# A change to a kernel

A Trainium2 kernel in raw Bass. Each change is traced through the code before it is run; then its result is given, and at the end why.

## The inputs

From the reference program:

~~~python
kernel_name = 'mk_flamingo_gated_d1_seqx_r8_f286f3'
~~~

The reference program's inputs, by name, type and shape:

~~~text
x: float32 [2, 512, 128]
ctx_1024: float32 [2, 32, 128]
g_xattn: float32 [1]
g_ffn: float32 [1]
L0_xattn_Wq: float32 [128, 512]
L0_xattn_Wk: float32 [128, 512]
L0_xattn_Wv: float32 [128, 512]
L0_xattn_Wo: float32 [512, 128]
L0_xattn_bo: float32 [128]
L0_ffn_router_w: float32 [8, 128]
L0_ffn_w_gate: float32 [8, 128, 256]
L0_ffn_w_up: float32 [8, 128, 256]
L0_ffn_w_down: float32 [8, 256, 128]
~~~

## The kernel

This version passes the check below. Parts that the changes do not touch are left out, as marked.

~~~python
import math
from contextlib import ExitStack
import concourse.bass as bass
from concourse import mybir
P = 128
F32 = mybir.dt.float32
F32R = mybir.dt.float32r
BF16 = mybir.dt.bfloat16
U32 = mybir.dt.uint32
ALU = mybir.AluOpType
ACT = mybir.ActivationFunctionType
AX_X = mybir.AxisListType.X
def gated_cross_attention_and_top2_experts(
    nc: bass.Bass,
    x: bass.AP,
    ctx: bass.AP,
    g_xattn: bass.AP,
    g_ffn: bass.AP,
    Wq: bass.AP,
    Wk: bass.AP,
    Wv: bass.AP,
    Wo: bass.AP,
# ... lines 23 to 28 left out
):
    B, S, D = x.shape
    M = ctx.shape[1]
    HID = Wq.shape[1]
    DH = 64
    HEADS = HID // DH
    E, _, H = w_gate.shape
    T = S // P
    NT = B * T
    HC = HID // P
    HM = HEADS * M
    FC = H // P
    SCALE = DH ** -0.5
    LN_EPS = 1e-5
    GATE_EPS = 1e-10
    assert D == P and B == 2 and S == 512 and HM == 256 and E == 8 and FC == 2
    EP = 2
    ROUNDS = E // EP
    UNITS = EP * B * FC
    PAIRS = EP * B
    LAG = 2
    HEADSTART = 13
    WARM0, WARM1, WARM2, WARM3, WARM4, WARM5 = 8, 4, 4, 4, 4, 4
    LOOPS = ROUNDS - 2
    x_rows = x.rearrange("b (p t) d -> p b t d", t=T)
    out_rows = out.rearrange("b (p t) d -> p b t d", t=T)
    ctx_rows = ctx.rearrange("b m d -> (b m) d")
    Wo_rows = Wo.rearrange("(c k) n -> k c n", k=P)
    with ExitStack() as stack:
        def sb(name, shape, dt=F32):
            return stack.enter_context(nc.sbuf_tensor(name, shape, dt))
        def sem(name):
            return stack.enter_context(nc.semaphore(name))
        bank = [stack.enter_context(nc.psum_tensor(f"bank{i}", [P, 512], F32)) for i in range(8)]
        gates_dram = nc.dram_tensor("gates_dram", [E, B * S], F32, kind="Internal").ap()
        ident = sb("ident", [P, P])
# ... lines 65 to 86 left out
        u_sb = sb("u_sb", [P, B, 2, D])
# ... lines 88 to 117 left out
        gates = sb("gates", [P, NT, E])
# ... lines 119 to 129 left out
        gate_row = sb("gate_row", [P, PAIRS, S])
# ... lines 131 to 138 left out
        in_gate_row = [sem(f"in_gate_row{i}") for i in range(PAIRS)]
        gates_stored = [sem(f"gates_stored{b}") for b in range(B)]
# ... lines 141 to 149 left out
        m_made, m_out, u_made, u_out = sem("m_made"), sem("m_out"), sem("u_made"), sem("u_out")
# ... lines 151 to 158 left out
        probs_made = [sem(f"probs_made{p}") for p in range(NT // 2)]
        probsT_made, probsT_out = sem("probsT_made"), sem("probsT_out")
        attn_made, x2_made = sem("attn_made"), sem("x2_made")
        ln2, pow2, xn2_made = sem("ln2"), sem("pow2"), sem("xn2_made")
        xn2T_made, xn2_hi_made, xn2_lo_made = sem("xn2T_made"), sem("xn2_hi_made"), sem("xn2_lo_made")
        logits_made, logits_out = sem("logits_made"), sem("logits_out")
        top8_made, top8_at_made, chosen_made, gate_step, gates_made = (
            sem("top8_made"), sem("top8_at_made"), sem("chosen_made"), sem("gate_step"), sem("gates_made"))
        gate_exp_made = sem("gate_exp_made")
        gatesT_made, gatesT_out = sem("gatesT_made"), sem("gatesT_out")
        w_hi_done, w_lo_done = sem("w_hi_done"), sem("w_lo_done")
        gate_done, up_done, down_done = sem("gate_done"), sem("up_done"), sem("down_done")
        silu_done, hid_done, hid_hi_done, hid_lo_done = (
            sem("silu_done"), sem("hid_done"), sem("hid_hi_done"), sem("hid_lo_done"))
        weighted_done, acc_done = sem("weighted_done"), sem("acc_done")
        accT_made, y_made = sem("accT_made"), sem("y_made")
        gate_bank, up_bank, down_bank = bank[0:2], bank[2:4], bank[4:6]
        probsT_bank = [bank[2], bank[3], bank[6], bank[7]]
        attn_bank = [bank[4], bank[5], bank[6], bank[7]]
        logits_bank = gatesT_bank = [bank[5], bank[7]]
        def unit_of(n):
            m = n % UNITS
            return m // (EP * FC), (m // FC) % EP, m % FC
        def normalise(eng, p):
            eng.wait_ge(exp_made, 2 * p + 2)
            eng.wait_ge(inv_made, p + 1)
            if p >= 2:
                eng.wait_ge(probsT_made, p - 1)
            eng.tensor_tensor(
                probs[:, p % 2].rearrange("p t (h m) -> p (t h) m", m=M),
                expd[:, p % 2].rearrange("p t (h m) -> p (t h) m", m=M),
                row_inv[:, p % 2].unsqueeze(2).broadcast_to([P, 2 * HEADS, M]), ALU.mult).then_inc(probs_made[p], 1)
        block = stack.enter_context(nc.Block())
        @block.sync
        def _(sp):
            sp.dma_start(ctx_sb[:], ctx_rows).then_inc(in_ctx, 16)
            sp.dma_start(wq_sb[:], Wq).then_inc(in_wq, 16)
            sp.dma_start(wv_sb[:], Wv).then_inc(in_wv, 16)
            sp.dma_start(wo_sb[:], Wo_rows).then_inc(in_wo, 16)
            sp.dma_start(g_raw[:, 0:1], g_xattn.rearrange("(a n) -> a n", a=1).broadcast_to([P, 1])).then_inc(in_g, 16)
            sp.dma_start(g_raw[:, 1:2], g_ffn.rearrange("(a n) -> a n", a=1).broadcast_to([P, 1])).then_inc(in_g, 16)
            sp.dma_start(x_sb[:, 1], x_rows[:, 1]).then_inc(in_x[1], 16)
            sp.dma_start(rw_sb[:], router_w).then_inc(in_rw, 16)
            sp.dma_start(bo_sb[:], bo.rearrange("(a n) -> a n", a=1).broadcast_to([P, D])).then_inc(in_bo, 16)
            def load_gate_up(e, k):
                for i, w in enumerate((w_gate, w_up)):
                    sp.dma_start(raw_gu[:, k, i], w[bass.ds(e, 1)].rearrange("a d h -> (a d) h")).then_inc(in_gu[k], 16)
            def load_down(e, k):
                sp.dma_start(raw_d[:, k], w_down[bass.ds(e, 1)].rearrange("a (c p) d -> (a p) c d", p=P)
                             ).then_inc(in_d[k], 16)
            for k in range(EP):
                load_gate_up(k, k)
            for k in range(EP):
                load_down(k, k)
            def load_gate_row(e, q):
                half, k = q // EP, q % EP
                src = gates_dram[bass.ds(e, 1), half * S:(half + 1) * S]
                sp.dma_start(gate_row[:, q], src.broadcast_to([P, S])).then_inc(in_gate_row[q], 16)
            def pass_gates(b):
                sp.wait_ge(gatesT_out, b + 1)
                sp.dma_start(gates_dram[:, b * S:(b + 1) * S], gatesT[:, b * S:(b + 1) * S]
                             ).then_inc(gates_stored[b], 16)
                sp.wait_ge(gates_stored[b], 16)
                for k in range(EP):
                    load_gate_row(k, b * EP + k)
            def next_weights(i, r):
                sp.wait_ge(w_lo_done, r * 4 + (i + 1))
                load = load_gate_up if i < EP else load_down
                load(r * EP + (EP + i % EP), i % EP)
            def next_gate_row(q, r):
                sp.wait_ge(weighted_done, r * PAIRS + (q + 1))
                load_gate_row(r * EP + (EP + q % EP), q)
            next_weights(0, 0)
            next_weights(1, 0)
            pass_gates(0)
            next_weights(2, 0)
            next_weights(3, 0)
            pass_gates(1)
            with sp.Fori(0, LOOPS) as j:
                for q in range(PAIRS):
                    next_weights(q, j + 1)
                    next_gate_row(q, j)
            for q in range(PAIRS):
                next_gate_row(q, ROUNDS - 2)
            for b in range(B):
                sp.wait_ge(y_made, b + 1)
                sp.dma_start(out_rows[:, b], y[:, b]).then_inc(out_stored[b], 16)
            for b in range(B):
                sp.wait_ge(out_stored[b], 16)
        @block.gpsimd
        def _(pool):
            nc.gpsimd.memset(ident[:], 0.0).then_inc(zeroed, 1)
            pool.wait_ge(zeroed, 1)
            nc.gpsimd.affine_select(out=ident[:], in_=ident[:], compare_op=ALU.not_equal, fill=1.0, base=0,
                                    pattern=[[-1, P]], channel_multiplier=1).then_inc(ident_made, 1)
            nc.gpsimd.memset(center[:], -1.0 / D).then_inc(zeroed, 1)
            pool.wait_ge(zeroed, 2)
            nc.gpsimd.affine_select(out=center[:], in_=center[:], compare_op=ALU.not_equal, fill=1.0 - 1.0 / D,
                                    base=0, pattern=[[-1, P]], channel_multiplier=1).then_inc(center_made, 1)
# ... lines 258 to 263 left out
            def split_rest(raw, hi, lo, raw_in, raw_value, hi_value, free=None):
                pool.wait_ge(raw_in, raw_value)
                pool.wait_ge(w_hi_done, hi_value)
                if free:
                    pool.wait_ge(*free)
                nc.gpsimd.tensor_tensor(lo, raw, hi.bitcast(F32), ALU.subtract).then_inc(w_lo_done, 1)
            def rest_gate_up(k, i, free=None):
                split_rest(raw_gu[:, k], gu_hi[:, k], gu_lo[:, k], in_gu[k], (i + 1) * 32, i * 4 + (k + 1), free)
            def rest_down(k, i, free=None):
                split_rest(raw_d[:, k], d_hi[:, k], d_lo[:, k], in_d[k], (i + 1) * 16, i * 4 + (k + 3), free)
            def inv_std(b):
                pool.wait_ge(var1_made, b + 1)
                pool.wait_ge(const_made, 1)
                nc.gpsimd.tensor_tensor(rstd[:, b], var_eps[:, b], minus_half[:], ALU.pow).then_inc(pow1, 1)
            def add_bias(b):
                pool.wait_ge(bo_scaled, 1)
                pool.wait_ge(in_x[b], 16)
                nc.gpsimd.tensor_tensor(x_bias[:, b], x_sb[:, b],
                                        bo_sb[:].unsqueeze(1).broadcast_to([P, T, D]), ALU.add).then_inc(bias_made, 1)
            def inv_std2(b):
                pool.wait_ge(ln2, b + 1)
                nc.gpsimd.tensor_tensor(rstd2[:, b], var_eps2[:, b], minus_half[:], ALU.pow).then_inc(pow2, 1)
            def gate_exp(b):
                pool.wait_ge(const_made, 2)
                pool.wait_ge(top8_made, b + 1)
                nc.gpsimd.tensor_tensor(top2_exp[:, b, 0].rearrange("p (t k) -> p t k", k=2),
                                        inv_e[:].rearrange("p (t k) -> p t k", k=2),
                                        top8[:, b * T:(b + 1) * T, 0:2], ALU.pow).then_inc(gate_exp_made, 1)
            def add_pair(q, first=0):
                half = (q // EP) % B
                pool.wait_ge(weighted_done, first + (q + 1))
                pool.wait_ge(acc_done, first + (q + 2))
                nc.gpsimd.tensor_tensor(acc[:, half], acc[:, half], weighted[:, q % 2], ALU.add).then_inc(acc_done, 1)
            def unit(n, j):
                turn, m = n // UNITS, n % UNITS
                if m == 5:
                    rest_gate_up(0, j + (turn + 1), (up_done, j * UNITS + (n + 1)))
                if m == 7:
                    rest_gate_up(1, j + (turn + 1), (up_done, j * UNITS + (n + 1)))
                if m == 0:
                    rest_down(0, j + turn, (down_done, j * UNITS + (n - LAG)))
                if m == 2:
                    rest_down(1, j + turn, (down_done, j * UNITS + (n - LAG)))
                if n % 2 == 1:
                    add_pair((n - 5) // 2, j * PAIRS)
            inv_std(0)
            inv_std(1)
            add_bias(0)
            rest_gate_up(0, 0)
            add_bias(1)
            rest_gate_up(1, 0)
            inv_std2(0)
            normalise(pool, 2)
            rest_down(0, 0)
            normalise(pool, 3)
            gate_exp(0)
            rest_down(1, 0)
            for b in range(B):
                nc.gpsimd.memset(acc[:, b], 0.0).then_inc(acc_done, 1)
            inv_std2(1)
            gate_exp(1)
            for n in range(5, HEADSTART):
                unit(n, 0)
            with pool.Fori(0, LOOPS) as j:
                for n in range(HEADSTART, HEADSTART + UNITS):
                    unit(n, j)
            for q in range(ROUNDS * PAIRS - 4, ROUNDS * PAIRS):
                add_pair(q)
        @block.scalar
        def _(act):
            act.dma_start(wk_sb[:], Wk).then_inc(in_wk, 16)
            act.dma_start(x_sb[:, 0], x_rows[:, 0]).then_inc(in_x[0], 16)
            nc.scalar.preload_act_table(ACT.Exp)
            act.wait_ge(wqT_made, 1)
            nc.scalar.activation(wqT[:], bank[6][:], ACT.Copy).then_inc(wqT_out, 1)
            act.wait_ge(xT_made, 1)
            nc.scalar.activation(xT[:, 0:T], bank[2][:], ACT.Copy).then_inc(xT_out, 1)
            act.wait_ge(m_made, 1)
            nc.scalar.activation(m_sb[:].rearrange("p b h m -> p h b m"),
                                 bank[4][:].rearrange("p (h b m) -> p h b m", b=B, m=M), ACT.Copy).then_inc(m_out, 1)
            act.wait_ge(in_g, 32)
            nc.scalar.activation(g_tanh[:], g_raw[:], ACT.Tanh).then_inc(tanh_made, 1)
            act.wait_ge(xT_made, 2)
            nc.scalar.activation(xT[:, T:NT], bank[3][:], ACT.Copy).then_inc(xT_out, 1)
            def round_gate_up(k, i, free=None):
                act.wait_ge(in_gu[k], (i + 1) * 32)
                if free:
                    act.wait_ge(*free)
                nc.scalar.activation(gu_hi[:, k], raw_gu[:, k], ACT.Copy).then_inc(w_hi_done, 1)
            def round_down(k, i, free=None):
                act.wait_ge(in_d[k], (i + 1) * 16)
                if free:
                    act.wait_ge(*free)
                nc.scalar.activation(d_hi[:, k], raw_d[:, k], ACT.Copy).then_inc(w_hi_done, 1)
            round_gate_up(0, 0)
            def exponentials(p):
                act.wait_ge(shift_made, p + 1)
                act.wait_ge(scale1_made, p // 2 + 1)
                if p >= 2:
                    act.wait_ge(probs_made[p - 2], 1)
                for t in range(2):
                    nc.scalar.activation(expd[:, p % 2, t], shifted[:, p % 2, t], ACT.Exp,
                                         scale=rstd_scale[:, 2 * p + t:2 * p + t + 1]).then_inc(exp_made, 1)
            def probsT_copy(p):
                act.wait_ge(probsT_made, p + 1)
                if p >= 2:
                    act.wait_ge(attn_made, p - 1)
                nc.scalar.activation(probsT[:, p % 2], probsT_bank[p][:], ACT.Copy).then_inc(probsT_out, 1)
            def tokens2_round(b):
                act.wait_ge(xn2T_made, b + 1)
                nc.scalar.activation(xn2T_hi[:, b], bank[6][:], ACT.Copy).then_inc(xn2_hi_made, 1)
            exponentials(0)
            exponentials(1)
            round_gate_up(1, 0)
            round_down(0, 0)
            round_down(1, 0)
            probsT_copy(0)
            exponentials(2)
            probsT_copy(1)
            exponentials(3)
            nc.scalar.preload_act_table(ACT.Silu)
            tokens2_round(0)
            def silu(n, first=0):
                act.wait_ge(gate_done, first + (n + 1))
                if n >= 2:
                    act.wait_ge(hid_done, first + (n - 1))
                nc.scalar.activation(silu_g[:, n % 2], gate_bank[n % 2][:], ACT.Silu).then_inc(silu_done, 1)
            def hid_round(n, first=0):
                act.wait_ge(hid_done, first + (n + 1))
                if n >= 4:
                    act.wait_ge(down_done, first + (n - 3))
                nc.scalar.activation(hid_hi[:, n % 4], hid[:, n % 2], ACT.Copy).then_inc(hid_hi_done, 1)
            def unit(n, j=0, last=False):
                silu(n, j * UNITS)
                turn, m = n // UNITS, n % UNITS
                if m == 5 and not last:
                    round_gate_up(0, j + (turn + 1), (up_done, j * UNITS + (n + 1)))
                if m == 7 and not last:
                    round_gate_up(1, j + (turn + 1), (up_done, j * UNITS + (n + 1)))
                if m == 0 and n > 0:
                    round_down(0, j + turn, (down_done, j * UNITS + (n - LAG)))
                if m == 2 and n > 2:
                    round_down(1, j + turn, (down_done, j * UNITS + (n - LAG)))
                hid_round(n, j * UNITS)
            unit(0)
            probsT_copy(2)
            unit(1)
            probsT_copy(3)
            unit(2)
            unit(3)
            tokens2_round(1)
            for n in range(4, HEADSTART):
                unit(n)
            with act.Fori(0, LOOPS) as j:
                for n in range(HEADSTART, HEADSTART + UNITS):
                    unit(n, j)
            for n in range(ROUNDS * UNITS - 3, ROUNDS * UNITS):
                unit(n, last=True)
        @block.vector
        def _(dve):
            nc.vector.memset(blank[:], 0.0).then_inc(blank_made, 1)
            def statistics(b):
                dve.wait_ge(in_x[b], 16)
                for t in range(T):
                    nc.vector.bn_stats(stats[:, b * T + t], x_sb[:, b, t]).then_inc(stat1_step, 1)
                dve.wait_ge(stat1_step, 2 * T * b + T)
                for t in range(T):
                    nc.vector.bn_aggr(mean_var[:, b * T + t], stats[:, b * T + t]).then_inc(stat1_step, 1)
                dve.wait_ge(stat1_step, 2 * T * b + 2 * T)
                nc.vector.tensor_scalar(var_eps[:, b], mean_var[:, b * T:(b + 1) * T, 1], LN_EPS, None,
                                        ALU.add).then_inc(var1_made, 1)
            def exp_scale(b):
                dve.wait_ge(pow1, b + 1)
                nc.vector.tensor_scalar(rstd_scale[:, b * T:(b + 1) * T], rstd[:, b], SCALE, None,
                                        ALU.mult).then_inc(scale1_made, 1)
# ... lines 439 to 452 left out
                for k in range(2):
                    h4 = 2 * k + r
                    nc.vector.tensor_copy(v_diag[rows, :, :, k, h4 * M:(h4 + 1) * M],
                                          v[:, :, k].rearrange("p j b m -> p b j m")).then_inc(v_out, 1)
            statistics(1)
            exp_scale(0)
            dve.wait_ge(tanh_made, 1)
            dve.wait_ge(in_bo, 16)
            nc.vector.tensor_scalar(bo_sb[:], bo_sb[:], g_tanh[:, 0:1], None, ALU.mult).then_inc(bo_scaled, 1)
            def fold_out():
                dve.wait_ge(u_made, 1)
                nc.vector.tensor_copy(u_sb[:], bank[5][:]).then_inc(u_out, 1)
            def split_router():
                dve.wait_ge(rwT_made, 1)
                nc.vector.tensor_copy(rwT[:], bank[6][:, 0:E]).then_inc(rwT_out, 1)
                dve.wait_ge(rwT_out, 1)
                nc.vector.tensor_copy(rwT_parts[:, 0], rwT[:]).then_inc(rwT_out, 1)
                dve.wait_ge(rwT_out, 2)
                nc.vector.tensor_tensor(rwT_parts[:, 1], rwT[:], rwT_parts[:, 0].bitcast(F32),
                                        ALU.subtract).then_inc(rwT_out, 1)
            def shift(p):
                dve.wait_ge(scores_made, p + 1)
                sc = bank[p % 2][:].rearrange("p (h m) -> p h m", m=M)
                nc.vector.tensor_reduce(row_max[:, p % 2], sc, AX_X, ALU.max).then_inc(max_made, 1)
                dve.wait_ge(max_made, p + 1)
                if p >= 2:
                    dve.wait_ge(exp_made, 2 * p - 2)
                nc.vector.tensor_tensor(shifted[:, p % 2].rearrange("p t (h m) -> p (t h) m", m=M), sc,
                                        row_max[:, p % 2].unsqueeze(2).broadcast_to([P, 2 * HEADS, M]),
                                        ALU.subtract).then_inc(shift_made, 1)
            def sums(p):
                dve.wait_ge(exp_made, 2 * p + 2)
                nc.vector.tensor_reduce(row_sum[:, p % 2], expd[:, p % 2].rearrange("p t (h m) -> p (t h) m", m=M),
                                        AX_X, ALU.add).then_inc(sum_made, 1)
                dve.wait_ge(sum_made, p + 1)
                if p >= 2:
                    dve.wait_ge(probs_made[p - 2], 1)
                nc.vector.reciprocal(row_inv[:, p % 2], row_sum[:, p % 2]).then_inc(inv_made, 1)
            def residual(p):
                b, t = p // 2, 2 * (p % 2)
                dve.wait_ge(attn_made, p + 1)
                dve.wait_ge(bias_made, 1 + b)
                nc.vector.scalar_tensor_tensor(out=x2[:, b, t:t + 2], in0=attn_bank[p][:, 0:2 * D].rearrange("p (t d) -> p t d", t=2),
                                               scalar=g_tanh[:, 0:1], in1=x_bias[:, b, t:t + 2],
                                               op0=ALU.mult, op1=ALU.add).then_inc(x2_made, 1)
                dve.wait_ge(x2_made, p + 1)
                for i in range(2):
                    nc.vector.bn_stats(stats2[:, 2 * p + i], x2[:, b, t + i]).then_inc(stat2_step, 1)
                dve.wait_ge(stat2_step, 4 * p + 2)
                for i in range(2):
                    nc.vector.bn_aggr(mean_var2[:, 2 * p + i], stats2[:, 2 * p + i]).then_inc(stat2_step, 1)
                dve.wait_ge(stat2_step, 4 * p + 4)
            def statistics2(b):
                nc.vector.tensor_scalar(var_eps2[:, b], mean_var2[:, b * T:(b + 1) * T, 1], LN_EPS, None,
                                        ALU.add).then_inc(ln2, 1)
            def normalise2(b):
                dve.wait_ge(pow2, b + 1)
                for t in range(T):
                    nc.vector.tensor_scalar(xn2[:, b * T + t], x2[:, b, t], mean_var2[:, b * T + t, 0:1],
                                            rstd2[:, b, t:t + 1], ALU.subtract, ALU.mult).then_inc(xn2_made, 1)
            def tokens2_rest(b):
                dve.wait_ge(xn2_hi_made, b + 1)
                nc.vector.tensor_tensor(xn2T_lo[:, b], bank[6][:], xn2T_hi[:, b].bitcast(F32),
                                        ALU.subtract).then_inc(xn2_lo_made, 1)
            def sum_logits(b):
                dve.wait_ge(logits_made, b + 1)
                nc.vector.tensor_reduce(logits[:, b * T:(b + 1) * T],
                                        logits_bank[b][:, 0:T * 2 * E].rearrange("p (t w e) -> p t e w", w=2, e=E),
                                        AX_X, ALU.add).then_inc(logits_out, 1)
            def top_values(b):
                dve.wait_ge(logits_out, b + 1)
                for t in range(T):
                    top = nc.vector.max(top8[:, b * T + t], logits[:, b * T + t])
                top.then_inc(top8_made, 1)
            def top_places(b):
                dve.wait_ge(top8_made, b + 1)
                for t in range(T):
                    at = nc.vector.max_index(top8_at[:, b * T + t], top8[:, b * T + t], logits[:, b * T + t])
                at.then_inc(top8_at_made, 1)
            def mark_chosen(b):
                dve.wait_ge(const_made, 3)
                dve.wait_ge(top8_at_made, b + 1)
                nc.vector.tensor_tensor(is_chosen[:, b].rearrange("p (t k) e -> p t k e", k=2),
                                        expert_no[:].unsqueeze(1).unsqueeze(1).broadcast_to([P, T, 2, E]),
                                        top8_at[:, b * T:(b + 1) * T, 0:2].unsqueeze(3).broadcast_to([P, T, 2, E]),
                                        ALU.is_equal).then_inc(chosen_made, 1)
            def gate_values(b):
                pair = "p (t k) -> p t k"
                sig = top2_sig[:, b, 0].rearrange(pair, k=2)
                dve.wait_ge(gate_exp_made, b + 1)
                nc.vector.tensor_scalar(top2_exp[:, b, 1], top2_exp[:, b, 0], 1.0, None, ALU.add).then_inc(gate_step, 1)
                yield
                dve.wait_ge(gate_step, 6 * b + 1)
                nc.vector.reciprocal(top2_sig[:, b, 0], top2_exp[:, b, 1]).then_inc(gate_step, 1)
                yield
                dve.wait_ge(gate_step, 6 * b + 2)
                nc.vector.scalar_tensor_tensor(out=gate_sum[:, b, 0], in0=sig[:, :, 0], scalar=GATE_EPS,
                                               in1=sig[:, :, 1], op0=ALU.add, op1=ALU.add).then_inc(gate_step, 1)
                yield
                dve.wait_ge(gate_step, 6 * b + 3)
                nc.vector.reciprocal(gate_sum[:, b, 1], gate_sum[:, b, 0]).then_inc(gate_step, 1)
                yield
                dve.wait_ge(gate_step, 6 * b + 4)
                nc.vector.tensor_tensor(top2_sig[:, b, 1].rearrange(pair, k=2), sig,
                                        gate_sum[:, b, 1].unsqueeze(2).broadcast_to([P, T, 2]), ALU.mult).then_inc(gate_step, 1)
                yield
                dve.wait_ge(gate_step, 6 * b + 5)
                dve.wait_ge(chosen_made, b + 1)
                nc.vector.tensor_tensor(chosen_gate[:, b], is_chosen[:, b],
                                        top2_sig[:, b, 1].unsqueeze(2).broadcast_to([P, 2 * T, E]), ALU.mult).then_inc(gate_step, 1)
                yield
                dve.wait_ge(gate_step, 6 * b + 6)
                both = chosen_gate[:, b].rearrange("p (t k) e -> p t k e", k=2)
                nc.vector.tensor_tensor(gates[:, b * T:(b + 1) * T], both[:, :, 0], both[:, :, 1], ALU.add).then_inc(gates_made, 1)
                yield
            def gatesT_copy(b):
                dve.wait_ge(gatesT_made, b + 1)
                nc.vector.tensor_copy(gatesT[:, b * S:(b + 1) * S], gatesT_bank[b][0:E, :]).then_inc(gatesT_out, 1)
            def hidden(n, first=0):
                dve.wait_ge(silu_done, first + (n + 1))
                dve.wait_ge(up_done, first + (n + 1))
                if n >= 2:
                    dve.wait_ge(hid_lo_done, first + (n - 1))
                nc.vector.tensor_tensor(hid[:, n % 2], up_bank[n % 2][:], silu_g[:, n % 2], ALU.mult).then_inc(hid_done, 1)
            def hidden_rest(n, first=0):
                dve.wait_ge(hid_hi_done, first + (n + 1))
                nc.vector.tensor_tensor(hid_lo[:, n % 4], hid[:, n % 2], hid_hi[:, n % 4].bitcast(F32),
                                        ALU.subtract).then_inc(hid_lo_done, 1)
            def weigh(q, j=0):
                dve.wait_ge(down_done, j * UNITS + (2 * q + 2))
                dve.wait_ge(in_gate_row[q % PAIRS], (j + (q // PAIRS + 1)) * 16)
                dve.wait_ge(acc_done, j * PAIRS + (q + 1))
                nc.vector.tensor_tensor(weighted[:, q % 2], down_bank[q % 2][:], gate_row[:, q % PAIRS],
                                        ALU.mult).then_inc(weighted_done, 1)
            def unit(n, j=0):
                hidden(n, j * UNITS)
                if n % 2 == 1 and n >= 5:
                    weigh((n - 5) // 2, j)
                hidden_rest(n, j * UNITS)
            shift(0)
            shift(1)
            sums(0)
            normalise(dve, 0)
            sums(1)
            normalise(dve, 1)
            fold_out()
            exp_scale(1)
            shift(2)
            split_router()
            residual(0)
            residual(1)
            statistics2(0)
            shift(3)
            sums(2)
            normalise2(0)
            tokens2_rest(0)
            sums(3)
            values = gate_values(0)
            hidden(0)
            sum_logits(0)
            hidden_rest(0)
            top_values(0)
            hidden(1)
            top_places(0)
            residual(2)
            hidden_rest(1)
            mark_chosen(0)
            hidden(2)
            next(values)
            residual(3)
            next(values)
            statistics2(1)
            hidden_rest(2)
            next(values)
            next(values)
            hidden(3)
            next(values)
            next(values)
            normalise2(1)
            next(values)
            hidden_rest(3)
            tokens2_rest(1)
            gatesT_copy(0)
            hidden(4)
            hidden_rest(4)
            sum_logits(1)
            hidden(5)
            weigh(0)
            hidden_rest(5)
            top_values(1)
            top_places(1)
            mark_chosen(1)
            hidden(6)
            values = gate_values(1)
            next(values)
            hidden_rest(6)
            next(values)
            next(values)
            hidden(7)
            next(values)
            weigh(1)
            next(values)
            next(values)
            hidden_rest(7)
            next(values)
            hidden(8)
            hidden_rest(8)
            gatesT_copy(1)
            for n in range(9, HEADSTART):
                unit(n)
            with dve.Fori(0, LOOPS) as j:
                for n in range(HEADSTART, HEADSTART + UNITS):
                    unit(n, j)
            for n in range(ROUNDS * UNITS - 3, ROUNDS * UNITS):
                unit(n)
            for q in range(ROUNDS * PAIRS - 2, ROUNDS * PAIRS):
                weigh(q)
            for b in range(B):
                dve.wait_ge(accT_made, b + 1)
                nc.vector.scalar_tensor_tensor(out=y[:, b], in0=bank[6 + b][:].rearrange("p (t d) -> p t d", t=T),
                                               scalar=g_tanh[:, 1:2], in1=x2[:, b], op0=ALU.mult, op1=ALU.add).then_inc(y_made, 1)
        @block.tensor
        def _(pe):
            def keep_warm(times, free_bank):
                for _ in range(times):
                    nc.tensor.matmul(free_bank[:], blank[:, 0:P], blank[:], start=True, stop=True)
# ... lines 679 to 681 left out
            pe.wait_ge(in_ctx, 16)
            nc.tensor.transpose(bank[7][:, 0:B * M], ctx_sb[:], ident[0:B * M, 0:B * M]).then_inc(ctxT_made, 1)
            def project_ctx(w, w_in, bk, made):
                pe.wait_ge(w_in, 16)
                for c in range(HC):
                    mm = nc.tensor.matmul(bk[:, c * B * M:(c + 1) * B * M], w[:, c * P:(c + 1) * P], ctxT[:],
                                          start=True, stop=True)
                mm.then_inc(made, 1)
            def turn_tokens(b):
                pe.wait_ge(in_x[b], 16)
                for t in range(T):
                    mm = nc.tensor.transpose(bank[2 + b][:, t * P:(t + 1) * P], x_sb[:, b, t], ident[:])
                mm.then_inc(xT_made, 1)
            pe.wait_ge(ctxT_out, 1)
            project_ctx(wk_sb, in_wk, bank[5], k_made)
            pe.wait_ge(center_made, 1)
            pe.wait_ge(in_wq, 16)
            for c in range(HC):
                mm = nc.tensor.matmul(bank[6][:, c * D:(c + 1) * D], wq_sb[:, c * P:(c + 1) * P], center[:],
                                      start=True, stop=True)
            mm.then_inc(wqT_made, 1)
            turn_tokens(0)
            pe.wait_ge(wqT_out, 1)
# ... lines 705 to 710 left out
            turn_tokens(1)
            def fold_out():
                pe.wait_ge(v_out, 4)
                pe.wait_ge(in_wo, 16)
                for b in range(B):
                    for g in range(2):
                        for k in range(2):
                            mm = nc.tensor.matmul(bank[5][:, (2 * b + g) * D:(2 * b + g + 1) * D], v_diag[:, b, g, k],
                                                  wo_sb[:, 2 * g + k], start=(k == 0), stop=(k == 1))
                mm.then_inc(u_made, 1)
            def scores(p):
                b = p // 2
                pe.wait_ge(xT_out, b + 1)
                pe.wait_ge(m_out, 1)
                if p >= 2:
                    pe.wait_ge(shift_made, p - 1)
                for t in range(2):
                    mm = nc.tensor.matmul(bank[p % 2][:, t * HM:(t + 1) * HM], xT[:, 2 * p + t],
                                          m_sb[:, b].rearrange("p h m -> p (h m)"), start=True, stop=True)
                mm.then_inc(scores_made, 1)
            def turn_probs(p):
                pe.wait_ge(probs_made[p], 1)
                if p < 2:
                    pe.wait_ge(xT_out, p + 1)
                if p == 2:
                    pe.wait_ge(xn2_lo_made, 1)
                for t in range(2):
                    for g in range(2):
                        at = (2 * t + g) * P
                        mm = nc.tensor.transpose(probsT_bank[p][:, at:at + P], probs[:, p % 2, t, g * P:(g + 1) * P], ident[:])
                mm.then_inc(probsT_made, 1)
            def attention(p):
                b = p // 2
                pe.wait_ge(probsT_out, p + 1)
                pe.wait_ge(u_out, 1)
                for t in range(2):
                    for g in range(2):
                        mm = nc.tensor.matmul(attn_bank[p][:, t * D:(t + 1) * D], probsT[:, p % 2, t, g],
                                              u_sb[:, b, g], start=(g == 0), stop=(g == 1))
                mm.then_inc(attn_made, 1)
            def turn_tokens2(b):
                pe.wait_ge(xn2_made, T * (b + 1))
                for t in range(T):
                    mm = nc.tensor.transpose(bank[6][:, t * P:(t + 1) * P], xn2[:, b * T + t], ident[:])
                mm.then_inc(xn2T_made, 1)
            def route(b):
                pe.wait_ge(rwT_out, 3)
                pe.wait_ge(xn2_lo_made, b + 1)
                pe.wait_ge(x2_made, 2 * b + 2)
                for t in range(T):
                    for i, xt in enumerate((xn2T_hi, xn2T_lo)):
                        mm = nc.tensor.matmul(logits_bank[b][:, t * 2 * E:(t + 1) * 2 * E], xt[:, b, t * P:(t + 1) * P],
                                              rwT_parts[:].rearrange("p w e -> p (w e)"), start=(i == 0), stop=(i == 1))
                mm.then_inc(logits_made, 1)
            def turn_gates(b):
                pe.wait_ge(gates_made, b + 1)
                pe.wait_ge(logits_out, b + 1)
                for t in range(T):
                    mm = nc.tensor.transpose(gatesT_bank[b][0:E, t * P:(t + 1) * P], gates[:, b * T + t], ident[:])
                mm.then_inc(gatesT_made, 1)
            scores(0)
            scores(1)
            fold_out()
            keep_warm(WARM1, bank[7])
            pe.wait_ge(in_rw, 16)
            nc.tensor.transpose(bank[6][:, 0:E], rw_sb[:], ident[0:E, 0:E]).then_inc(rwT_made, 1)
            turn_probs(0)
            keep_warm(WARM2, bank[7])
            attention(0)
            turn_probs(1)
            scores(2)
            attention(1)
            scores(3)
            keep_warm(WARM3, bank[7])
            pe.wait_ge(rwT_out, 1)
            turn_tokens2(0)
            keep_warm(WARM4, bank[7])
            def gate_up(n, j=0, first_of_half=False):
                half, k, c = unit_of(n)
                cols = slice(c * P, (c + 1) * P)
                dest = ((gate_bank[n % 2], gate_done), (up_bank[n % 2], up_done))
                def product(i, w, xt, start=False, stop=False):
                    mm = nc.tensor.matmul(dest[i][0][:], w[:, k, i, cols], xt[:, half], start=start, stop=stop)
                    if stop:
                        mm.then_inc(dest[i][1], 1)
                pe.wait_ge(w_lo_done, (j + n // UNITS) * 4 + (k + 1))
                if n >= 2:
                    pe.wait_ge(hid_done, j * UNITS + (n - 1))
                if first_of_half:
                    pe.wait_ge(xn2_hi_made, half + 1)
                    for i in range(2):
                        product(i, gu_hi, xn2T_hi, start=True)
                        product(i, gu_lo, xn2T_hi)
                    pe.wait_ge(xn2_lo_made, half + 1)
                    for i in range(2):
                        product(i, gu_hi, xn2T_lo, stop=True)
                else:
                    for i in range(2):
                        product(i, gu_hi, xn2T_hi, start=True)
                        product(i, gu_lo, xn2T_hi)
                        product(i, gu_hi, xn2T_lo, stop=True)
            def down(n, j=0):
                half, k, c = unit_of(n)
                q = n // FC
                pe.wait_ge(hid_lo_done, j * UNITS + (n + 1))
                pe.wait_ge(w_lo_done, (j + n // UNITS) * 4 + (k + 3))
                if c == 0 and q >= 2:
                    pe.wait_ge(weighted_done, j * PAIRS + (q - 1))
                terms = [(d_hi, hid_hi), (d_lo, hid_hi), (d_hi, hid_lo)]
                for s, (w, h) in enumerate(terms):
                    mm = nc.tensor.matmul(down_bank[q % 2][:], w[:, k, c], h[:, n % 4],
                                          start=(c == 0 and s == 0), stop=(c == FC - 1 and s == len(terms) - 1))
                mm.then_inc(down_done, 1)
            pe.wait_ge(shift_made, 4)
            pe.wait_ge(probsT_out, 2)
            gate_up(0, first_of_half=True)
            turn_probs(2)
            route(0)
            gate_up(1)
            attention(2)
            turn_probs(3)
            gate_up(2)
            attention(3)
            down(0)
            gate_up(3)
            down(1)
            turn_gates(0)
            pe.wait_ge(x2_made, 3)
            turn_tokens2(1)
            gate_up(4, first_of_half=True)
            pe.wait_ge(gatesT_out, 1)
            down(2)
            route(1)
            for n in range(5, HEADSTART):
                gate_up(n)
                down(n - LAG)
                if n == 8:
                    turn_gates(1)
            with pe.Fori(0, LOOPS) as j:
                for n in range(HEADSTART, HEADSTART + UNITS):
                    gate_up(n, j)
                    down(n - LAG, j)
            for n in range(ROUNDS * UNITS - 3, ROUNDS * UNITS):
                gate_up(n)
                down(n - LAG)
            for n in range(ROUNDS * UNITS - LAG, ROUNDS * UNITS):
                down(n)
            for b in range(B):
                pe.wait_ge(acc_done, B + ROUNDS * PAIRS - EP * (B - 1 - b))
                for t in range(T):
                    mm = nc.tensor.transpose(bank[6 + b][:, t * P:(t + 1) * P], acc[:, b, t * P:(t + 1) * P], ident[:])
                mm.then_inc(accT_made, 1)
_INS = ['x', 'ctx_1024', 'g_xattn', 'g_ffn', 'L0_xattn_Wq', 'L0_xattn_Wk', 'L0_xattn_Wv', 'L0_xattn_Wo',
        'L0_xattn_bo', 'L0_ffn_router_w', 'L0_ffn_w_gate', 'L0_ffn_w_up', 'L0_ffn_w_down']
_OUTS = [((2, 512, 128), 'float32')]
def kernel(**inputs):
# ... lines 867 to 872 left out
    for name in _INS:
        a = _np.ascontiguousarray(inputs[name])
        arrays[f"in_{name}_dram"] = a
        args.append(nc.dram_tensor(f"in_{name}_dram", a.shape, _mybir.dt.from_np(a.dtype), kind="ExternalInput").ap())
    for i, (shape, dtype) in enumerate(_OUTS):
        dt = _mybir.dt.from_np(_np.dtype(dtype))
        args.append(nc.dram_tensor(f"out_{i}_dram", shape, dt, kind="ExternalOutput").ap())
# ... lines 880 to 884 left out
~~~

## The check

Each version is built for the chip and then run in the instruction-level simulator with its race detector on. The run must end, and the outputs must be finite and agree with the reference within bounds. A version can fail by a data race, a semaphore race, a deadlock, NaN or inf, wrong values, a read of memory that it has not written, or a refusal by the build. The simulator fills memory that was never written with NaN and refuses most reads of bytes that still belong to an earlier tile. The race detector takes semaphore waits and drains, with what follows from them, as order. Queue order serves between TensorE's matmuls and transposes, except in the row-tile case below; on another engine it does not order a compute instruction's write after an earlier compute instruction's read, whatever the distance. It also counts as data races, when nothing orders them, two engines on one PSUM bank and 32-partition quadrant, reads included; two matmuls from different row tiles of one tiling mode into one bank and quadrant; and two Pool instructions in which different Q7 cores both read or both write the same 16 partitions, the cores being counted from each operand's start partition. A wait on an engine's compute instruction covers its earlier compute instructions. Most reads of SBUF or PSUM bytes last written under another tensor's name are refused, padding included.

## Change 1, to the kernel above

~~~diff
--- before.py
+++ after.py
@@ -49,6 +49,8 @@
     LAG = 2
     HEADSTART = 13
     WARM0, WARM1, WARM2, WARM3, WARM4, WARM5 = 8, 4, 4, 4, 4, 4
+    SPREAD_AT = (5, 6, 8, 9)
+    TURN_AT = (5, 9)
     LOOPS = ROUNDS - 2
     x_rows = x.rearrange("b (p t) d -> p b t d", t=T)
     out_rows = out.rearrange("b (p t) d -> p b t d", t=T)
@@ -165,6 +167,7 @@
         top8_made, top8_at_made, chosen_made, gate_step, gates_made = (
             sem("top8_made"), sem("top8_at_made"), sem("chosen_made"), sem("gate_step"), sem("gates_made"))
         gate_exp_made = sem("gate_exp_made")
+        spread_made, gate_spread = sem("spread_made"), sem("gate_spread")
         gatesT_made, gatesT_out = sem("gatesT_made"), sem("gatesT_out")
         w_hi_done, w_lo_done = sem("w_hi_done"), sem("w_lo_done")
         gate_done, up_done, down_done = sem("gate_done"), sem("up_done"), sem("down_done")
@@ -175,7 +178,9 @@
         gate_bank, up_bank, down_bank = bank[0:2], bank[2:4], bank[4:6]
         probsT_bank = [bank[2], bank[3], bank[6], bank[7]]
         attn_bank = [bank[4], bank[5], bank[6], bank[7]]
-        logits_bank = gatesT_bank = [bank[5], bank[7]]
+        logits_bank = [bank[5], bank[7]]
+        gatesT_bank = [bank[7], bank[7]]
+        spread_bank = [bank[6], bank[6]]
         def unit_of(n):
             m = n % UNITS
             return m // (EP * FC), (m // FC) % EP, m % FC
@@ -218,9 +223,6 @@
                 sp.wait_ge(gatesT_out, b + 1)
                 sp.dma_start(gates_dram[:, b * S:(b + 1) * S], gatesT[:, b * S:(b + 1) * S]
                              ).then_inc(gates_stored[b], 16)
-                sp.wait_ge(gates_stored[b], 16)
-                for k in range(EP):
-                    load_gate_row(k, b * EP + k)
             def next_weights(i, r):
                 sp.wait_ge(w_lo_done, r * 4 + (i + 1))
                 load = load_gate_up if i < EP else load_down
@@ -234,6 +236,8 @@
             next_weights(2, 0)
             next_weights(3, 0)
             pass_gates(1)
+            for b in range(B):
+                sp.wait_ge(gates_stored[b], 16)
             with sp.Fori(0, LOOPS) as j:
                 for q in range(PAIRS):
                     next_weights(q, j + 1)
@@ -314,13 +318,13 @@
             rest_gate_up(1, 0)
             inv_std2(0)
             normalise(pool, 2)
+            normalise(pool, 3)
             rest_down(0, 0)
-            normalise(pool, 3)
+            rest_down(1, 0)
+            inv_std2(1)
             gate_exp(0)
-            rest_down(1, 0)
             for b in range(B):
                 nc.gpsimd.memset(acc[:, b], 0.0).then_inc(acc_done, 1)
-            inv_std2(1)
             gate_exp(1)
             for n in range(5, HEADSTART):
                 unit(n, 0)
@@ -372,14 +376,16 @@
             def tokens2_round(b):
                 act.wait_ge(xn2T_made, b + 1)
                 nc.scalar.activation(xn2T_hi[:, b], bank[6][:], ACT.Copy).then_inc(xn2_hi_made, 1)
+            act.wait_ge(u_made, 1)
+            nc.scalar.activation(u_sb[:], bank[5][:], ACT.Copy).then_inc(u_out, 1)
             exponentials(0)
             exponentials(1)
             round_gate_up(1, 0)
             round_down(0, 0)
+            probsT_copy(0)
+            probsT_copy(1)
+            exponentials(2)
             round_down(1, 0)
-            probsT_copy(0)
-            exponentials(2)
-            probsT_copy(1)
             exponentials(3)
             nc.scalar.preload_act_table(ACT.Silu)
             tokens2_round(0)
@@ -405,15 +411,19 @@
                 if m == 2 and n > 2:
                     round_down(1, j + turn, (down_done, j * UNITS + (n - LAG)))
                 hid_round(n, j * UNITS)
-            unit(0)
+            def spread_copy(q):
+                act.wait_ge(spread_made, q + 1)
+                nc.scalar.activation(gate_row[:, q], spread_bank[q // EP][:], ACT.Copy).then_inc(gate_spread, 1)
+            silu(0)
             probsT_copy(2)
-            unit(1)
+            hid_round(0)
             probsT_copy(3)
-            unit(2)
-            unit(3)
-            tokens2_round(1)
-            for n in range(4, HEADSTART):
+            for n in range(1, HEADSTART):
                 unit(n)
+                if n == 3:
+                    tokens2_round(1)
+                if n + 1 in SPREAD_AT:
+                    spread_copy(SPREAD_AT.index(n + 1))
             with act.Fori(0, LOOPS) as j:
                 for n in range(HEADSTART, HEADSTART + UNITS):
                     unit(n, j)
@@ -459,9 +469,6 @@
             dve.wait_ge(tanh_made, 1)
             dve.wait_ge(in_bo, 16)
             nc.vector.tensor_scalar(bo_sb[:], bo_sb[:], g_tanh[:, 0:1], None, ALU.mult).then_inc(bo_scaled, 1)
-            def fold_out():
-                dve.wait_ge(u_made, 1)
-                nc.vector.tensor_copy(u_sb[:], bank[5][:]).then_inc(u_out, 1)
             def split_router():
                 dve.wait_ge(rwT_made, 1)
                 nc.vector.tensor_copy(rwT[:], bank[6][:, 0:E]).then_inc(rwT_out, 1)
@@ -580,7 +587,10 @@
                                         ALU.subtract).then_inc(hid_lo_done, 1)
             def weigh(q, j=0):
                 dve.wait_ge(down_done, j * UNITS + (2 * q + 2))
-                dve.wait_ge(in_gate_row[q % PAIRS], (j + (q // PAIRS + 1)) * 16)
+                if q < PAIRS:
+                    dve.wait_ge(gate_spread, q + 1)
+                else:
+                    dve.wait_ge(in_gate_row[q % PAIRS], (j + q // PAIRS) * 16)
                 dve.wait_ge(acc_done, j * PAIRS + (q + 1))
                 nc.vector.tensor_tensor(weighted[:, q % 2], down_bank[q % 2][:], gate_row[:, q % PAIRS],
                                         ALU.mult).then_inc(weighted_done, 1)
@@ -595,71 +605,71 @@
             normalise(dve, 0)
             sums(1)
             normalise(dve, 1)
-            fold_out()
             exp_scale(1)
             shift(2)
-            split_router()
             residual(0)
             residual(1)
             statistics2(0)
             shift(3)
+            normalise2(0)
+            split_router()
             sums(2)
-            normalise2(0)
             tokens2_rest(0)
             sums(3)
-            values = gate_values(0)
+            first_gates = gate_values(0)
+            second_gates = gate_values(1)
             hidden(0)
             sum_logits(0)
             hidden_rest(0)
+            residual(2)
+            hidden(1)
+            residual(3)
+            statistics2(1)
+            hidden_rest(1)
             top_values(0)
-            hidden(1)
+            hidden(2)
             top_places(0)
-            residual(2)
-            hidden_rest(1)
+            hidden_rest(2)
             mark_chosen(0)
-            hidden(2)
-            next(values)
-            residual(3)
-            next(values)
-            statistics2(1)
-            hidden_rest(2)
-            next(values)
-            next(values)
+            normalise2(1)
             hidden(3)
-            next(values)
-            next(values)
-            normalise2(1)
-            next(values)
+            next(first_gates)
+            next(first_gates)
+            next(first_gates)
             hidden_rest(3)
+            next(first_gates)
+            next(first_gates)
+            next(first_gates)
+            next(first_gates)
             tokens2_rest(1)
-            gatesT_copy(0)
             hidden(4)
             hidden_rest(4)
             sum_logits(1)
+            top_values(1)
+            top_places(1)
             hidden(5)
             weigh(0)
             hidden_rest(5)
-            top_values(1)
-            top_places(1)
             mark_chosen(1)
+            next(second_gates)
+            next(second_gates)
             hidden(6)
-            values = gate_values(1)
-            next(values)
+            next(second_gates)
+            next(second_gates)
             hidden_rest(6)
-            next(values)
-            next(values)
+            next(second_gates)
+            next(second_gates)
+            gatesT_copy(0)
             hidden(7)
-            next(values)
+            next(second_gates)
             weigh(1)
-            next(values)
-            next(values)
             hidden_rest(7)
-            next(values)
             hidden(8)
             hidden_rest(8)
-            gatesT_copy(1)
             for n in range(9, HEADSTART):
                 unit(n)
+                if n == 10:
+                    gatesT_copy(1)
             with dve.Fori(0, LOOPS) as j:
                 for n in range(HEADSTART, HEADSTART + UNITS):
                     unit(n, j)
@@ -749,8 +759,8 @@
                                               u_sb[:, b, g], start=(g == 0), stop=(g == 1))
                 mm.then_inc(attn_made, 1)
             def turn_tokens2(b):
-                pe.wait_ge(xn2_made, T * (b + 1))
-                for t in range(T):
+                for t in range(T):
+                    pe.wait_ge(xn2_made, T * b + t + 1)
                     mm = nc.tensor.transpose(bank[6][:, t * P:(t + 1) * P], xn2[:, b * T + t], ident[:])
                 mm.then_inc(xn2T_made, 1)
             def route(b):
@@ -762,9 +772,20 @@
                         mm = nc.tensor.matmul(logits_bank[b][:, t * 2 * E:(t + 1) * 2 * E], xt[:, b, t * P:(t + 1) * P],
                                               rwT_parts[:].rearrange("p w e -> p (w e)"), start=(i == 0), stop=(i == 1))
                 mm.then_inc(logits_made, 1)
+            def spread_gates(b, k):
+                pe.wait_ge(gates_made, b + 1)
+                if (b, k) != (0, 0):
+                    pe.wait_ge(gate_spread, b * EP + k)
+                for t in range(T):
+                    mm = nc.tensor.transpose(spread_bank[b][:, t * P:(t + 1) * P],
+                                             gates[:, b * T + t, k:k + 1].broadcast_to([P, P]), ident[:])
+                mm.then_inc(spread_made, 1)
             def turn_gates(b):
                 pe.wait_ge(gates_made, b + 1)
-                pe.wait_ge(logits_out, b + 1)
+                if b == 0:
+                    pe.wait_ge(logits_out, 2)
+                else:
+                    pe.wait_ge(gatesT_out, 1)
                 for t in range(T):
                     mm = nc.tensor.transpose(gatesT_bank[b][0:E, t * P:(t + 1) * P], gates[:, b * T + t], ident[:])
                 mm.then_inc(gatesT_made, 1)
@@ -774,14 +795,15 @@
             keep_warm(WARM1, bank[7])
             pe.wait_ge(in_rw, 16)
             nc.tensor.transpose(bank[6][:, 0:E], rw_sb[:], ident[0:E, 0:E]).then_inc(rwT_made, 1)
+            scores(2)
+            scores(3)
             turn_probs(0)
             keep_warm(WARM2, bank[7])
             attention(0)
             turn_probs(1)
-            scores(2)
+            keep_warm(WARM3, bank[7])
             attention(1)
-            scores(3)
-            keep_warm(WARM3, bank[7])
+            keep_warm(WARM5, bank[7])
             pe.wait_ge(rwT_out, 1)
             turn_tokens2(0)
             keep_warm(WARM4, bank[7])
@@ -829,23 +851,26 @@
             gate_up(1)
             attention(2)
             turn_probs(3)
+            keep_warm(WARM5, bank[4])
+            attention(3)
             gate_up(2)
-            attention(3)
             down(0)
             gate_up(3)
             down(1)
-            turn_gates(0)
             pe.wait_ge(x2_made, 3)
             turn_tokens2(1)
             gate_up(4, first_of_half=True)
-            pe.wait_ge(gatesT_out, 1)
+            pe.wait_ge(logits_out, 1)
             down(2)
             route(1)
             for n in range(5, HEADSTART):
+                if n in SPREAD_AT:
+                    q = SPREAD_AT.index(n)
+                    spread_gates(q // EP, q % EP)
                 gate_up(n)
                 down(n - LAG)
-                if n == 8:
-                    turn_gates(1)
+                if n in TURN_AT:
+                    turn_gates(TURN_AT.index(n))
             with pe.Fori(0, LOOPS) as j:
                 for n in range(HEADSTART, HEADSTART + UNITS):
                     gate_up(n, j)
~~~

### Trace

1. The diff, in order.
 - Constants SPREAD_AT (5,6,8,9) and TURN_AT (5,9); semaphores spread_made and gate_spread.
 - gatesT_bank becomes bank 7 twice; spread_bank is bank 6 twice; logits stay in banks 5 and 7.
 - SP: the first four gate_row loads go, and the gates_stored waits move before the loop.
 - Pool: normalise(3), both rest_down, inv_std2(1) and gate_exp(0) are reordered.
 - ACT: takes the u_sb copy from bank 5; probsT_copy(0), probsT_copy(1) and round_down(1,0) move; unit(0) is split; spread_copy is added.
 - DVE: fold_out goes, weigh waits change, and the prologue is reordered.
 - PE: turn_tokens2 waits per t; spread_gates is new; turn_gates, scores, attention(3) and keep_warm move.

2. Can the ACT copy of u_sb stall early? `act.wait_ge(u_made, 1)` needs PE fold_out, behind scores(0) and scores(1). Those need xT_out and m_out, both issued earlier on ACT; v_out 4 and in_wo do not depend on exponentials. Part of the v_out code is left out, but the change does not touch it. ACT may read PSUM and write fp32 SBUF. Bank 5 is next written by attention(1), after attention(0) waited for u_out 1.

3. Early PE order: scores(2) waits shift_made 1 and scores(3) waits 2, so banks 0 and 1 and both row_max slots are free. turn_probs(0) needs probs_made[0], from DVE before any removed line. ACT probsT_copy(0) raises probsT_out to 1, attention(0) follows, then turn_probs(1), probsT_copy(1), attention(1). DVE residual(0) and residual(1) get attn_made 1 and 2. ACT exponentials(2) needs shift_made 3, scale1_made 2 and probs_made[0], all earlier on their queues. shift(3) needs exp_made 4, already met. No cycle.

4. Does delaying split_router endanger bank 6? PE wrote rwT there and writes it next in turn_tokens2(0), behind `pe.wait_ge(rwT_out, 1)`. normalise2(0) before it needs only pow2 1, and Pool issues inv_std2(0) before normalise(2). The per-t waits are 1..4 for b=0 and 5..8 for b=1, one increment per tile from in-order DVE instructions, so each transpose reads a finished tile.

5. Pool: normalise(3) needs inv_made 4 and probsT_made 2. sums(3) follows tokens2_rest(0), which needs ACT tokens2_round(0) and PE turn_tokens2(0). ACT reaches tokens2_round(0) through exponentials(3), which needs shift_made 4 and probs_made[1]. None needs w_lo_done 3 or 4. The w_hi_done order (gate 0, gate 1, down 0, down 1) is unchanged. inv_std2(1) needs ln2 2; does that need something behind it on Pool? statistics2(1) needs residual(3), hence attention(3). The latter precedes gate_up(2) and down(0), so the first rest_down is not even required.

6. The split of unit(0): silu(0), probsT_copy(2), hid_round(0), probsT_copy(3). PE passes gate_up(0), turn_probs(2), route(0), gate_up(1), attention(2), turn_probs(3), attention(3). hid_round(0) needs hidden(0), which DVE issues before any residual. DVE residual(2) needs attn_made 3. hidden(1) needs ACT silu(1), after probsT_copy(3), whose probsT_made 4 PE supplies before waiting. residual(3) then gets attn_made 4. gate_up(3) needs hid_done 2, from hidden(1). Closed. keep_warm on bank 4 follows route(0)'s x2_made 2, so residual(0) has read bank 4; down(0) starts it afresh later.

7. Generators: gate_values yields seven times. first_gates gets 3+4 calls, second_gates 2+2+2+1, so gates_made reaches 1 before tokens2_rest(1) and 2 after hidden(7). gate_step is 6 when the second starts, matching `6 * b + 1` = 7 after its first increment. Pool gate_exp(0) needs top8_made 1, which precedes the first call; gate_exp(1) needs top8_made 2, set before hidden(5).

8. Bank 5: down(2) starts bank 5 behind logits_out 1; gatesT no longer lives there, so the replaced wait suffices. Bank 7: route(1) waits x2_made 4, past residual(3). turn_gates(0) after n=5 waits logits_out 2, and DVE sum_logits(1) precedes hidden(5). turn_gates(1) after n=9 waits gatesT_out 1, issued before hidden(7). gatesT_copy(1) comes after unit(10), with no PE wait on it. Final accT writes to bank 7 follow acc_done 18, fed by later DVE weigh calls.

9. Bank 6 for spread: the first write, at n=5, has no gate_spread wait. Are the token readers finished? gate_up(4) and route(1) waited xn2_lo_made 2, and tokens2_rest(1) itself waited for ACT's read. Later writes wait gate_spread 1, 2, 3. ACT copies after units 4, 5, 7, 8; PE spreads before gate_up 5, 6, 8, 9. At n=8 PE needs gates_made 2, after hidden(7), whose gate_up(7) and silu(7) precede any spread for n=8. Closed without a cycle. The last copy is covered at the end through gate_spread 4, weigh(3) and acc_done.

10. Values: `gates[:, b*T+t, k:k+1].broadcast_to([P, P])` has the partition in dim 0 and step 0 along the free dim. Its transpose puts gates[p, t, k] at column t*128+p in every row. The old DMA row had that same order. q = b*EP+k matches the removed load_gate_row(k, b*EP+k). The operand is fp32 SBUF, the output 512 B per transpose in one bank; the Trainium skill does not say that a zero step is barred for TensorE.

11. weigh: q=0..3 wait gate_spread 1..4. q=4, j=0 waits in_gate_row[0] at 16, now the first load; j=1 waits 32; q=12 waits 48, the third load by `next_gate_row(q, ROUNDS - 2)`. Each load waits weighted_done of the previous reader, which also covers ACT's write. The loads read gates_dram after both gates_stored waits of 16; the Trainium skill (DMA: Bandwidth & Descriptors) says full completion of the first DMA must be awaited before a dependent one, and that is done.

12. SP stalls: pass_gates(0) waits gatesT_out 1, before hidden(7); the down weights behind it are first needed at ACT unit(8). pass_gates(1) waits for the copy after DVE unit(10); the gate/up weights behind it are first needed at ACT n=13. weigh(4) at n=13 needs SP's q=0 pass, w_lo_done 5 and weighted_done 1, both available. SP's q=3 pass needs w_lo_done 8, from Pool unit(10), and weighted_done 4, from n=11.

13. Removed DVE fold_out: only attention waits u_out, now from ACT. The WAR cases on DVE stay covered: row_sum slot 0 through exp_made 6, behind probs_made[0]; slot 1 through exp_made 8, behind probs_made[1].

14. No fault was found. The riskiest new access is the unguarded first spread write to bank 6 at n=5, closed by `pe.wait_ge(xn2_lo_made, half + 1)` in gate_up(4). The remaining doubt is the builder's view of the zero-step transpose operand. The forecast is a pass.

Verdict before the run: it passes the check (chance of passing: 90 in 100).

### Result

The version passed the check.

## Why change 1 passed

A near version failed with a data race:

~~~text
PsumBankConflict: PSUM bank conflict (core 0): DVE READ(bank3) and the earlier PE WRITE(bank3) both use PSUM bank 3, partitions 0-31, and nothing orders them: the earlier instruction is PE instruction #126 and engine DVE is only synchronized with PE instructions through #122.
Prior Instruction I-1251 :  PE Matmult out=[dt.float32@bank3_set:[[512, 128], [1, 512]]] in=[dt.bfloat16@blank_set:[[512, 128], [1, 512]], dt.bfloat16@blank_set:[[512, 128], [1, 128]]] start_tensor_calc=True stop_tensor_calc=True tile_size=(128, 128) tile_position=(0, 0) 
[cut]
~~~

From that version to this one:

~~~diff
--- before.py
+++ after.py
@@ -50,4 +50,6 @@
     HEADSTART = 13
     WARM0, WARM1, WARM2, WARM3, WARM4, WARM5 = 8, 4, 4, 4, 4, 4
+    SPREAD_AT = (5, 6, 8, 9)
+    TURN_AT = (5, 9)
     LOOPS = ROUNDS - 2
     x_rows = x.rearrange("b (p t) d -> p b t d", t=T)
@@ -421,6 +423,6 @@
                 if n == 3:
                     tokens2_round(1)
-                if 4 <= n < 4 + PAIRS:
-                    spread_copy(n - 4)
+                if n + 1 in SPREAD_AT:
+                    spread_copy(SPREAD_AT.index(n + 1))
             with act.Fori(0, LOOPS) as j:
                 for n in range(HEADSTART, HEADSTART + UNITS):
@@ -665,7 +667,8 @@
             hidden(8)
             hidden_rest(8)
-            gatesT_copy(1)
             for n in range(9, HEADSTART):
                 unit(n)
+                if n == 10:
+                    gatesT_copy(1)
             with dve.Fori(0, LOOPS) as j:
                 for n in range(HEADSTART, HEADSTART + UNITS):
@@ -849,5 +852,5 @@
             attention(2)
             turn_probs(3)
-            keep_warm(WARM5, bank[3])
+            keep_warm(WARM5, bank[4])
             attention(3)
             gate_up(2)
@@ -862,11 +865,11 @@
             route(1)
             for n in range(5, HEADSTART):
-                spread = n - 5
-                if spread < PAIRS:
-                    spread_gates(spread // EP, spread % EP)
+                if n in SPREAD_AT:
+                    q = SPREAD_AT.index(n)
+                    spread_gates(q // EP, q % EP)
                 gate_up(n)
                 down(n - LAG)
-                if n == 5 or n == 8:
-                    turn_gates(n // 8)
+                if n in TURN_AT:
+                    turn_gates(TURN_AT.index(n))
             with pe.Fori(0, LOOPS) as j:
                 for n in range(HEADSTART, HEADSTART + UNITS):
~~~

The easiest place to break was the filler burst that change 1 adds between `turn_probs(3)` and `attention(3)`. Its matmuls overwrite a whole bank and signal nobody, so every reader of that bank must already be finished.

This version uses `keep_warm(WARM5, bank[4])`. `residual(0)` read bank 4 and raised `x2_made`. PE passed `pe.wait_ge(x2_made, 2 * b + 2)` in `route(0)`, a wait for 2, before the burst. The next user of bank 4 is `down(0)`, which begins with start=True.

The near version wrote `keep_warm(WARM5, bank[3])`. Bank 3 is `up_bank[1]`, filled by `gate_up(1)` and read by DVE in `hidden(1)`. The next PE wait on that read is `hid_done` 2 in `gate_up(3)`, after the burst. The message names a 512-column matmul from `blank_set` into bank 3 against an unordered DVE read. Only `keep_warm` issues that matmul, and the read is likely `hidden(1)`.

The deciding rule is the check's own: two engines on one PSUM bank and quadrant must be ordered. The Trainium skill's PSUM page adds that such an overlap raises a hardware error on trn2. The burst could also replace the up product before it is read. A chip run of either version is not run.

Bank 6 is kept right separately: `gate_up(4)` waits `xn2_lo_made` 2 before the first spread.

The trace in hindsight. The forecast was right. Step 6 decided it: `x2_made` 2 in `route(0)` covers `residual(0)`'s read of bank 4. Step 14 ranked the bank 6 spread write as riskiest, and step 9 closes that one too.

Step 6 has two false details. It says DVE issues `hidden(0)` "before any residual", but `residual(0)` and `residual(1)` come before it; it precedes only `residual(2)` and `residual(3)`, which is all the argument needs. The other is "whose probsT_made 4 PE supplies before waiting". PE first waits `probsT_out` 3 in `attention(2)` and `probs_made[3]` in `turn_probs(3)`. Both are met without `hidden(1)`, so there is still no cycle.

Step 2 rested partly on left-out `v_out` code. The pass settles step 10's doubt for the build and simulator only: the zero-step transpose operand was accepted and gave right values.

To carry over. When warm-up matmuls are added or moved, take the bank they overwrite, find its last reader on each other engine, and check that PE is already ordered after those reads at that point, by a wait on the reader's semaphore or on one that covers it.
